# A change to a kernel

A Trainium2 kernel in raw Bass. Each change is traced through the code before it is run; then its result is given, and at the end why.

## The inputs

The reference program's inputs, by name, type and shape:

~~~text
x: float32 [8, 512, 256]
ctx_1024: float32 [8, 64, 256]
mask_BxS2_bf1: bool [8, 64]
mask_Bx1x1xS2_ff1: float32 [8, 1, 1, 64]
mask_SxS2_ik1: int32 [512, 64]
g_xattn: float32 [4]
g_ffn: float32 [4]
L0_xattn_Wq: float32 [256, 256]
L0_xattn_bq: float32 [256]
L0_xattn_Wkv: float32 [256, 512]
L0_xattn_bkv: float32 [512]
L0_xattn_Wo: float32 [256, 256]
L0_xattn_bo: float32 [256]
L0_ffn_gamma_light: float32 [256]
L0_ffn_wq_light: float32 [256, 512]
L0_ffn_wkv_light: float32 [256, 1024]
L0_ffn_wo_light: float32 [512, 256]
L0_ffn_q_routing_token: float32 [256]
L0_ffn_kv_routing_token: float32 [256]
L0_ffn_gamma_heavy: float32 [256]
L0_ffn_wq_heavy: float32 [256, 512]
L0_ffn_wkv_heavy: float32 [1024, 256]
L0_ffn_wo_heavy: float32 [512, 256]
L1_xattn_Wq: float32 [256, 256]
L1_xattn_bq: float32 [256]
L1_xattn_Wk: float32 [256, 256]
L1_xattn_bk: float32 [256]
L1_xattn_Wv: float32 [256, 256]
L1_xattn_bv: float32 [256]
L1_xattn_Wo: float32 [256, 256]
L1_xattn_bo: float32 [256]
L1_ffn_ln_gamma: float32 [256]
L1_ffn_ln_beta: float32 [256]
L1_ffn_fc1_q: int32 [256, 1024]
L1_ffn_fc1_scales: float32 [2, 1024]
L1_ffn_fc1_bias: float32 [1024]
L1_ffn_fc2_q: int32 [1024, 256]
L1_ffn_fc2_scales: float32 [8, 256]
L1_ffn_fc2_bias: float32 [256]
L2_xattn_Wq: float32 [256, 256]
L2_xattn_bq: float32 [256]
L2_xattn_Wk: float32 [256, 256]
L2_xattn_bk: float32 [256]
L2_xattn_Wv: float32 [256, 256]
L2_xattn_bv: float32 [256]
L2_ffn_wf: float32 [256, 256]
L2_ffn_uf: float32 [256, 256]
L2_ffn_bf: float32 [256]
L2_ffn_wi: float32 [256, 256]
L2_ffn_ui: float32 [256, 256]
L2_ffn_bi: float32 [256]
L2_ffn_wc: float32 [256, 256]
L2_ffn_uc: float32 [256, 256]
L2_ffn_bc: float32 [256]
L2_ffn_wo: float32 [256, 256]
L2_ffn_uo: float32 [256, 256]
L2_ffn_bo: float32 [256]
L2_ffn_in_c: float32 [256]
L3_xattn_w_q: float32 [256, 256]
L3_xattn_b_q: float32 [256]
L3_xattn_w_k: float32 [256, 256]
L3_xattn_b_k: float32 [256]
L3_xattn_w_v: float32 [256, 256]
L3_xattn_b_v: float32 [256]
L3_xattn_w_o: float32 [256, 256]
L3_xattn_b_o: float32 [256]
L3_ffn_gate_w: float32 [8, 256]
L3_ffn_rms_w: float32 [256]
L3_ffn_W1: float32 [8, 704, 256]
L3_ffn_W2: float32 [8, 704, 256]
L3_ffn_W3: float32 [8, 256, 704]
~~~

## The kernel

This version passes the check below. Parts that the changes do not touch are left out, as marked.

~~~python
from contextlib import ExitStack
from math import exp
import concourse.bass as bass
from concourse import mybir
import numpy as np
F32 = mybir.dt.float32
BF16 = mybir.dt.bfloat16
I32 = mybir.dt.int32
U8 = mybir.dt.uint8
ALU = mybir.AluOpType
ACT = mybir.ActivationFunctionType
AX_X = mybir.AxisListType.X
P = 128
B, S, D = 8, 512, 256
TB = S // P
NT = B * TB
KD = D // P
SC = 64
# ... lines 19 to 21 left out
G = 4
GR = P // G
# ... lines 24 to 26 left out
NE, DE = 8, 704
KE = -(-DE // P)
HE = DE // 2
# ... lines 30 to 32 left out
def shape_constants():
# ... lines 34 to 36 left out
    row = p % GR
# ... lines 38 to 65 left out
def constant_columns():
    at, cols = 0, {}
# ... lines 68 to 73 left out
CONST_AT, CONST_N = constant_columns()
# ... lines 75 to 85 left out
        self.tensor, self.at, self.end = tensor, first, end
# ... lines 87 to 103 left out
    def mark(self, ins):
        ins.then_inc(self.sem, 1)
        self.k += 1
# ... lines 107 to 111 left out
    def settle(self, back=0):
# ... lines 113 to 116 left out
def flamingo_kernel(nc, T, out, stages):
    ctx = ExitStack()
    with ctx:
# ... lines 120 to 141 left out
        x_all = sb("x_all", [P, NT + TB, D])
        consts = sb("consts", [P, CONST_N])
        ctx2T = sb("ctx2T", [P, KD, B, 2 * SC])
# ... lines 145 to 148 left out
        xn = sb("xn", [P, TB, D])
        xnT = sb("xnT", [P, KD, S])
        stats = sb("stats", [P, TB, 6])
        mean_var = sb("mean_var", [P, TB, 2])
        var_eps = sb("var_eps", [P, TB])
        rstd = sb("rstd", [P, TB])
        moe_small = sb("moe_small", [P, MOE_N])
        PS = ctx.enter_context(nc.psum_tensor("PS", [P, 8, 512], F32))
        def const(name, rows=P):
            at, n = CONST_AT[name]
# ... lines 159 to 167 left out
        x_updated = sem("x_updated")
# ... lines 169 to 176 left out
        for k, name in enumerate(stages):
            s = Names()
            s.name, s.k = name, k
            s.previous = plans[-1] if plans else None
# ... lines 181 to 184 left out
            s.a = Carver(mem, 2 * W_N, 2 * W_N + A_N)
            s.mem = mem
# ... lines 187 to 193 stand in the diff
            s.gate_out = tg[:, 7:8]
            s.gate = tg[:, STAGES.index(name) // 2 + 4 * (STAGES.index(name) % 2):][:, 0:1]
# ... lines 196 to 204 left out
        def dve_layernorm(dve, order, s, i, last_read=None):
# ... lines 206 to 208 left out
            dve.sem_inc(spare, 1)
# ... lines 210 to 212 left out
            dve.tensor_scalar(var_eps[:], mean_var[:, :, 1], LN_EPS, None, ALU.add).then_inc(s.var_ready, 1)
# ... lines 214 to 222 left out
        def ln_variance(dve, order, s):
            order.settle()
            dve.sem_inc(spare, 1)
# ... lines 226 to 228 left out
            dve.tensor_scalar(var_eps[:], mean_var[:, :, 1], LN_EPS, None, ALU.add).then_inc(s.var_ready, 1)
# ... lines 230 to 236 left out
        def stage_start(eng, s):
            if not s.handed:
                eng.wait_ge(x_updated, s.x_before)
            if s.k >= 2:
                eng.wait_ge(sems_cleared, s.k - 1)
                eng.sem_inc(spare, 1)
# ... lines 243 to 246 left out
        def pool_rstd(pool, s, i):
            pool.wait_ge(s.var_ready, i + 1)
            nc.gpsimd.tensor_tensor(rstd[:], var_eps[:], minus_half[:], ALU.pow).then_inc(s.rstd_ready, 1)
# ... lines 250 to 261 left out
        env = Names()
        env.LN_MARKS, env.PS, env.act_copy_xnT, env.const = LN_MARKS, PS, act_copy_xnT, const
        env.ctx2T, env.dve_layernorm, env.ident, env.mean_var = ctx2T, dve_layernorm, ident, mean_var
        env.minus_half, env.nc, env.ones_bf = minus_half, nc, ones_bf
        env.pe_transpose_xn, env.pool_rstd, env.rstd, env.spare = pe_transpose_xn, pool_rstd, rstd, spare
        env.stage_start, env.stats, env.var_eps, env.x_all = stage_start, stats, var_eps, x_all
        env.x_updated, env.xn, env.xnT, env.zeros_ready = x_updated, xn, xnT, zeros_ready
        env.x_loaded = x_loaded
        env.pool_order, env.ln_stats, env.ln_variance, env.ln_apply = pool_order, ln_stats, ln_variance, ln_apply
        def load_x(sp, b):
            sp.dma_start(x_all[:, b * TB:(b + 1) * TB, :], T["x"][b].rearrange("(t p) d -> p t d", p=P)).then_inc(x_loaded[min(b, 2)], 16)
        def clear_sems(sp, k):
# ... lines 274 to 279 stand in the diff
                if k > 0:
                    sp.wait_ge(x_updated, NT * k)
                if k >= 2 and not s.handed:
                    clear_sems(sp, k)
# ... lines 284 to 291 left out
                for later in plans[k + 1:k + 2]:
                    for dst, src in later.first_loads:
                        sp.dma_start(dst, src).then_inc(later.keys_loaded, 16)
                    for dst, src in later.loads:
                        sp.dma_start(dst, src).then_inc(later.weights_loaded, 16)
                    if later.early_sync_program:
                        later.early_sync_program(sp, env, later)
# ... lines 299 to 305 stand in the diff
        @block.gpsimd
        def _(pool):
# ... lines 308 to 315 left out
        def _(act):
# ... lines 317 to 319 left out
            act.dma_start(xn[:], ctx_v).then_inc(ctx_loaded, 16)
# ... lines 321 to 324 left out
            for k in range(KD):
                act.wait_ge(ctx_psum, k + 1)
                src = PS[:, k, :].rearrange("p (b s) -> p b s", s=SC)
                for e in range(2):
                    nc.scalar.activation(ctx2T[:, k, :, e * SC:(e + 1) * SC], src, ACT.Copy).then_inc(ctx_ready, 1)
# ... lines 330 to 333 left out
        def _(dve):
# ... lines 335 to 338 left out
            dve.sem_inc(zeros_ready, 1)
# ... lines 340 to 357 left out
def plan_xattn(s, T, sem, small):
    L = s.name[:2]
    s.rope, s.masked = L == "L0", L in ("L0", "L1")
    take = s.w.take
    s.wq, s.wk, s.wv, s.wo = take(KD, D), take(KD, D), take(KD, D), take(KD, D)
    s.bq, s.bk, s.bv, s.bo = take(KD), take(KD), take(D), take(D)
# ... lines 364 to 384 left out
    s.kT = take(KD, B * SC)
    s.vbd = take(B, D)
    s.max, s.maxT = take(S), take(S)
    take = s.a.take
    s.kbd = take(B, KD, P)
    s.qT = take(3, KD, S)
    s.gbo = take(D)
    s.mean_var, s.var_eps, s.rstd = take(NT, 2), take(NT), take(NT)
# ... lines 393 to 398 stand in the diff
        s.mask_row = take(B * SC // 2).bitcast(BF16)
# ... lines 400 to 407 stand in the diff
        "den_psum", "recip_ready", "o_ready", "y_psum", "biased")}
    s.front = plan_routing(s, T, sem, small) if L == "L3" else None
    s.turns = B + 4 if s.front else B + 2
    s.units = plan_units(s, T, sem, small) if L == "L0" else None
# ... lines 412 to 416 left out
def wait_for(eng, sem, value):
    if not (isinstance(value, int) and value <= 0):
        eng.wait_ge(sem, value)
def all_turns(eng, turn, order=None, marks=0):
# ... lines 421 to 429 left out
    turn(B, 0, ahead=False, drain=True)
BANK_O, BANK_DEN, BANK_M = 4, 5, 6
def xattn_pe(pe, e, s):
    PS, nc = e.PS, e.nc
# ... lines 434 to 442 stand in the diff
            nc.tensor.matmul(PS[:, f, :], e.const("swap"), s.kT[:, f, :], start=True, stop=True)\
                .then_inc(s.sems["swap_psum"], 1)
    def token_values(p):
        wait_for(pe, s.sems["v_ready"], 2 * (p - 1))
        for i in range(2):
            for k in range(KD):
                last = nc.tensor.matmul(PS[:, BANK_O + p % 2, i * D:(i + 1) * D], e.ctx2T[:, k, 2 * p + i, :], s.wv[:, k, :],
# ... lines 450 to 467 left out
    def scores(b, f):
# ... lines 469 to 472 left out
        wait_for(pe, s.sems["exp_ready"], 2 * (b - 1) + f)
# ... lines 474 to 487 stand in the diff
        pe.wait_ge(s.sems["max_ready"], 2 * (b + 1))
        if s.front and b == 0:
            pe.wait_ge(s.sems["v_ready"], B)
        if s.front:
            wait_for(pe, s.sems["recip_ready"], KD * (b - 1) + 1)
        columns = s.max.rearrange("p (c t) -> p t c", t=TB)
        for t in range(TB):
            last = nc.tensor.transpose(PS[:, BANK_DEN if s.front else BANK_M, t * P:(t + 1) * P], columns[:, t, :], e.ident)
        last.then_inc(s.sems["maxT_psum"], 1)
    def scores_of_keys(b, f, after):
        pe.wait_ge(s.sems["maxT_ready"], b + 1)
# ... lines 499 to 505 stand in the diff
        last.then_inc(s.sems["shifted_psum"], 1)
    def values(b, f):
        if b == 0 and f == 0:
            pe.wait_ge(s.sems["v_ready"], B)
        pe.wait_ge(s.sems["exp_ready"], 2 * b + f + 1)
# ... lines 511 to 517 stand in the diff
        wait_for(pe, s.sems["recip_ready"], KD * b + f)
        if s.front:
# ... lines 520 to 525 left out
    def project_out(b, t):
# ... lines 527 to 530 left out
        if t % 2 == 1:
            last.then_inc(s.sems["y_psum"], 1)
# ... lines 533 to 535 left out
    def turn_y(b):
        pe.wait_ge(m.sems["y_ready"], TB * (b + 1))
# ... lines 538 to 558 left out
        nc.tensor.matmul(out, e.const("before"), m.picked[:, TB * NE:(2 * TB + 1) * NE], start=True, stop=False)
# ... lines 560 to 569 left out
    for n in range(s.turns):
        now, before, old, route, place = turn_of(s, n)
# ... lines 572 to 579 left out
        if n + 1 < B:
# ... lines 581 to 586 left out
            wait_for(pe, e.x_updated, s.x_before + TB * (n - 2) if n > 2 else 0)
# ... lines 588 to 605 left out
        def banks_free():
# ... lines 607 to 611 left out
            else:
                wait_for(pe, e.x_updated, s.x_before + TB * min(n - 2, B) if n > 2 else 0)
# ... lines 614 to 649 left out
    u.sum, u.minus_mean, u.ssq, u.rstd, u.n2 = (c.take(NT) for _ in range(5))
# ... lines 651 to 654 left out
    u.sems = {n: sem(f"{s.name}_unit_{n}") for n in ("summed", "mean", "squared", "scaled", "ready", "product", "dot", "dots")}
    u.stored = [sem(f"{s.name}_unit_stored{h}") for h in range(2)]
    return u
def units_sync(sp, e, s):
    u = s.units
    for b in range(EARLY_UNITS):
        if b == 3:
            sp.wait_ge(s.xnT_psum, KD * B)
            sp.wait_ge(u.stored[0], 16)
            sp.dma_start(e.xn[:], u.rows[0]).then_inc(s.next.parts[0].sems["loaded"], 16)
# ... lines 665 to 677 left out
def product(pool, e, u, b):
    pool.wait_ge(u.stored[b % 2], 16 * (b // 2 + 1))
    tiles = u.unit[:, b % 2, :, :]
    e.nc.gpsimd.tensor_tensor(tiles, tiles, u.token.rearrange("p (o d) -> p o d", o=1).broadcast_to([P, TB, D]), ALU.mult)\
        .then_inc(u.sems["product"], 1)
def dots(pool, e, u, b):
    c = slice(b * TB, (b + 1) * TB)
    pool.wait_ge(u.sems["dot"], TB * (b + 1))
# ... lines 686 to 698 stand in the diff
        nc.scalar.activation(e.xnT[:, k, :], PS[:, BANK_M + k, :], ACT.Copy).then_inc(s.xnT_ready, 1)
    def query(b, f):
# ... lines 701 to 703 left out
            wait_for(act, s.sems["swap_psum"], KD * (b + 1))
        nc.scalar.activation(s.raw[:, f, :] if s.rope else s.qT[:, b % 3, f, :], PS[:, BANK_M + f, :], ACT.Identity,
# ... lines 706 to 712 stand in the diff
        nc.scalar.activation(s.maxT, PS[:, BANK_DEN if s.front else BANK_M, :], ACT.Copy).then_inc(s.sems["maxT_ready"], 1)
    m = s.front
# ... lines 715 to 736 left out
    def normalised(b):
# ... lines 738 to 740 left out
        for t in range(TB):
            nc.scalar.activation(m.y_rows[b % Y_BUFS][:, t, 0:D], e.x_all[:, b * TB + t, :], ACT.Identity,
                                 bias=m.shift[:, b % 2, t:t + 1], scale=m.scale[:, b % 2, t:t + 1]).then_inc(m.sems["y_ready"], 1)
    def residual(b):
# ... lines 745 to 749 left out
        act.dma_start(m.T["out"][b * S:(b + 1) * S, :].rearrange("(t p) d -> p t d", p=P),
                      e.x_all[:, b * TB:(b + 1) * TB, :]).then_inc(m.out_stored, 16)
    def apply_norm(b):
        act.wait_ge(m.sems["xn_shift"], b + 1)
        wait_for(act, s.xnT_psum, KD * b)
        for t in range(TB):
            nc.scalar.activation(e.xn[:, t, :], e.x_all[:, b * TB + t, :], ACT.Identity,
                                 bias=m.xn_shift[:, b * TB + t:b * TB + t + 1], scale=s.rstd[:, b * TB + t:b * TB + t + 1]).then_inc(s.ln_ready, 1)
    u = s.units
    def unit_sums(b):
        act.wait_ge(e.x_updated, s.x_before + TB * (b + 1))
# ... lines 761 to 786 left out
    for n in range(s.turns):
        now, before, old, route, place = turn_of(s, n)
# ... lines 789 to 791 left out
        if handed and n == 1:
            act.wait_ge(e.x_updated, s.x_before)
# ... lines 794 to 820 left out
        if route:
            ratios(n - 3)
            copy_ranks(n - 3)
# ... lines 824 to 837 stand in the diff
        order.settle()
        c = slice(b * TB, (b + 1) * TB)
        dve.tensor_scalar(s.var_eps[:, c], s.mean_var[:, c, 1], LN_EPS, None, ALU.add).then_inc(s.var_ready, 1)
    def apply(b):
        dve.wait_ge(s.rstd_ready, b + 1)
# ... lines 843 to 849 stand in the diff
        tail_add(dve, e, handed, 0)
    stats(0)
    if handed:
        tail_sum(dve, e, handed, 1)
    dve.wait_ge(s.keys_loaded, 16 * len(s.first_loads))
    if s.masked:
# ... lines 856 to 865 left out
    dve.wait_ge(s.sems["k_ready"], KD)
# ... lines 867 to 886 left out
    dve.sem_inc(s.sems["keys"], 1)
# ... lines 888 to 913 left out
    def normalise(b, f):
# ... lines 915 to 918 left out
        dve.tensor_tensor(s.o[:, b % 2, f, :], PS[:, BANK_O, :], s.recip, ALU.mult).then_inc(s.sems["o_ready"], 1)
    def add_out(b):
# ... lines 921 to 927 stand in the diff
    if m:
# ... lines 929 to 984 left out
    def norm_stats(b):
        dve.wait_ge(e.x_updated, s.x_before + TB * (b + 1))
# ... lines 987 to 1017 left out
    for n in range(s.turns):
        now, before, old, route, place = turn_of(s, n)
        last = route and n >= B + 2
# ... lines 1021 to 1038 left out
        for b in s.stats_in_turn.get(n, ()):
            stats(b)
# ... lines 1041 to 1043 left out
            place_values(2)
            place_values(3)
# ... lines 1046 to 1051 stand in the diff
            normalise(n - 1, 0)
        if n + 2 < B and not m:
# ... lines 1054 to 1058 left out
def xattn_pool(pool, order, e, s):
    nc = e.nc
    m = s.front
    def xn_scales(b):
        c = slice(b * TB, (b + 1) * TB)
        pool.wait_ge(s.var_ready, b + 1)
        nc.gpsimd.tensor_tensor(s.rstd[:, c], s.var_eps[:, c], e.minus_half[:], ALU.pow).then_inc(s.rstd_ready, 1)
        if m:
            pool.wait_ge(s.rstd_ready, b + 1)
# ... lines 1068 to 1074 stand in the diff
    nc.gpsimd.memset(s.vbd, 0.0).then_inc(s.sems["zeroed"], 1)
    if handed:
        tail_sum_on_pool(pool, e, handed, 2)
        xn_scales(0)
        tail_sum_on_pool(pool, e, handed, 3)
        tail_sum_on_pool(pool, e, handed, 4)
    xn_scales(1)
# ... lines 1082 to 1091 stand in the diff
        order.mark(ins)
        order.settle()
    def norm_powers(b):
        pool.wait_ge(m.sems["norm_var"], b + 1)
        wait_for(pool, m.sems["residual"], TB * (b - 1))
        nc.gpsimd.tensor_tensor(m.rstd[:, b % 2, :, :].rearrange("p c t -> p (c t)"), m.var.rearrange("p c t -> p (c t)"),
                                m.minus_half, ALU.pow).then_inc(m.sems["norm_rstd"], 1)
    def row_ends(b):
        y, par = m.y_rows[b % Y_BUFS], b % 2
        pool.wait_ge(m.sems["share_ready"], b + 1)
        pool.wait_ge(m.sems["y_ready"], TB * (b + 1))
# ... lines 1103 to 1107 left out
        pool.sem_inc(m.sems["meta_ready"], 1)
# ... lines 1109 to 1176 left out
        now, before, old, route, place = turn_of(s, n)
# ... lines 1178 to 1212 left out
    s.sems = {n: sem(f"{s.name}_{n}") for n in (
        "setup", "var2_ready", "rstd2_ready", "hn_ready", "up_psum", "y_ready", "down_psum", "residual")}
    s.looks_ahead = True
    s.pe, s.act, s.dve, s.pool = ffn1_pe, ffn1_act, ffn1_dve, ffn1_pool
def ffn1_pe(pe, e, s):
    PS, nc = e.PS, e.nc
    pe.wait_ge(s.sems["setup"], 1)
    def front(i):
# ... lines 1221 to 1226 left out
                pe.wait_ge(s.sems["y_ready"], KF * i + n - 3)
# ... lines 1228 to 1235 left out
            pe.wait_ge(s.sems["y_ready"], KF * (i + 1))
# ... lines 1237 to 1240 left out
def ffn1_act(act, order, e, s):
    PS, nc = e.PS, e.nc
    act.wait_ge(s.weights_loaded, 16 * len(s.loads))
    def front(i):
# ... lines 1245 to 1254 left out
            nc.scalar.activation(s.yT[:, n, :], PS[:, 2 + n % 4, :], ACT.Silu, bias=s.b1[:, n:n + 1]).then_inc(s.sems["y_ready"], 1)
        front(i + 1)
def ffn1_dve(dve, order, e, s):
    PS = e.PS
# ... lines 1259 to 1264 left out
    def front(i):
        e.dve_layernorm(dve, order, s, i, last_read=(s.sems["residual"], 2 * i))
# ... lines 1267 to 1291 left out
def ffn1_pool(pool, order, e, s):
    nc = e.nc
    pool.wait_ge(s.sems["setup"], 1)
    def front(i):
# ... lines 1296 to 1300 left out
    bias = s.gb2.rearrange("p (o d) -> p o d", o=1).broadcast_to([P, TB, D])
    with pool.Fori(0, B) as i:
        order.turn(i, 1)
        tiles = e.x_all[:, bass.ds(i * TB, TB), :]
# ... lines 1305 to 1314 left out
    s.wq, s.wk, s.wv = take(KD, D), take(KD, D), take(KD, D)
    s.bq, s.bk, s.bv = take(KD), take(KD), take(D)
# ... lines 1317 to 1323 left out
    s.keep, s.bias = take(TB, SC), take(TB, SC)
    s.kT = take(KD, B * SC)
# ... lines 1326 to 1331 left out
    s.probsT = take(TB, P)
    s.sems = {n: sem(f"{s.name}_{n}") for n in (
        "k_psum", "k_ready", "qk_psum", "qk_ready", "v_psum", "v_ready", "setup", "scores", "shifted_ready",
        "exp_ready", "pT_psum", "pT_ready", "out_psum", "scaled")}
    s.pe, s.act, s.dve, s.pool = xattn2_pe, xattn2_act, xattn2_dve, xattn2_pool
def xattn2_pe(pe, e, s):
    PS, nc = e.PS, e.nc
# ... lines 1339 to 1344 left out
    pe.wait_ge(s.sems["k_ready"], KD + 1)
# ... lines 1346 to 1388 left out
    PS, nc = e.PS, e.nc
# ... lines 1390 to 1392 left out
        nc.scalar.activation(s.kT[:, f, :], PS[:, f, :], ACT.Identity, bias=s.bk[:, f:f + 1]).then_inc(s.sems["k_ready"], 1)
# ... lines 1394 to 1411 left out
    PS = e.PS
    dve.wait_ge(s.weights_loaded, 16 * len(s.loads))
    dve.tensor_copy(s.bq_wide, s.bq.rearrange("p (k o) -> p k o", o=1).broadcast_to([P, KD, P])).then_inc(s.sems["k_ready"], 1)
# ... lines 1415 to 1470 left out
    s.wo, s.uo = take(KD, D), take(KD, D)
# ... lines 1472 to 1483 left out
    s.a.at = s.a.end - (NT + TB) * D
    s.own = take(NT, D)
    s.last = take(TB, D)
    s.sems = {n: sem(f"{s.name}_{n}") for n in (
        "gate_psum", "gate_ready", "c_ready", "own_psum", "own_ready", "last_psum", "last_ready", "sum_ready", "pool_sum", "tanh_ready")}
# ... lines 1489 to 1491 left out
    PS, nc = e.PS, e.nc
# ... lines 1493 to 1524 left out
def ffn2_act(act, order, e, s):
    PS, nc = e.PS, e.nc
# ... lines 1527 to 1529 left out
    with act.Fori(0, B) as i:
        act.wait_ge(s.sems["c_ready"], i + 1)
        for g in range(3):
            for m in range(KD):
                act.wait_ge(s.sems["gate_psum"], NG * i + KD * g + m + 1)
                nc.scalar.activation(s.gates[:, g, m, :], PS[:, 2 + KD * g + m, :], ACT.Tanh if g == 2 else ACT.Sigmoid,
                                     bias=s.bg[:, g, m:m + 1]).then_inc(s.sems["gate_ready"], 1)
# ... lines 1537 to 1548 left out
        last = e.PS[:, 2:4, :].rearrange("p b (t d) -> p (b t) d", d=D)
# ... lines 1550 to 1561 left out
def tail_add(dve, e, f, b):
    dve.wait_ge(f.sems["tanh_ready"], b + 1)
    tiles = e.x_all[:, b * TB:(b + 1) * TB, :]
    dve.scalar_tensor_tensor(tiles, f.own[:, b * TB:(b + 1) * TB, :], f.gate, tiles, ALU.mult, ALU.add).then_inc(e.x_updated, TB)
def ffn2_dve(dve, order, e, s):
    PS = e.PS
# ... lines 1568 to 1593 left out
SLOT_ROWS = NE * RE + NE * P
# ... lines 1595 to 1597 left out
    m.T = T
# ... lines 1599 to 1603 left out
    m.stats, m.mean_var = c.take(TB, 6), c.take(TB, 2)
    m.var, m.rstd, m.minus_half, m.minus_gate = c.take(2, TB), c.take(2, 2, TB), c.take(2 * TB), c.take(1)
# ... lines 1606 to 1620 left out
    m.sems = {n: sem(f"{s.name}_{n}") for n in (
        "norm_var", "norm_rstd", "norm_ready", "y_ready", "residual", "yT_psum", "yT_ready", "lr_psum", "lr_ready",
        "xn_shift", "diff_ready", "ratio_ready", "share_ready", "picked", "ranks_psum", "ranks_ready", "slots", "meta_ready")}
# ... lines 1624 to 1636 left out
    s.T = T
    s.front = f = s.previous.front
# ... lines 1639 to 1654 left out
    s.sems = {n: sem(f"{s.name}_{n}") for n in (
        "tiles_ready", "rowT_psum", "rowT_ready", "up_psum", "gate_psum", "silu_ready", "meta_part", "meta_ready",
        "h_ready", "hT_psum", "hT_ready", "y_psum", "y_copied")}
# ... lines 1658 to 1662 left out
def moe_buffers(e, s):
# ... lines 1664 to 1667 left out
    xn = e.xn[:, :, :].rearrange("p t d -> p (t d)")
    m.row = [s.mem[:, 0:ROW_N]] + [xn[:, k * ROW_N:(k + 1) * ROW_N] for k in range(3)]
# ... lines 1670 to 1697 left out
def moe_pe(pe, e, s):
    PS, nc = e.PS, e.nc
# ... lines 1700 to 1709 left out
    def widen(j):
# ... lines 1711 to 1716 left out
        for g in range(2):
            for half in range(2):
                for k in range(KD):
                    at = (g * KD + k) * DE + half * HE
# ... lines 1721 to 1732 left out
    def narrow(j):
# ... lines 1734 to 1736 left out
        for n in range(KE):
            at = 2 * KD * DE + n * D
            last = nc.tensor.matmul(PS[:, 7, 0:D], m.hT[:, j % 2, n, :], w[:, :, at:at + D], start=n == 0, stop=n == KE - 1)
        last.then_inc(s.sems["y_psum"], 1)
# ... lines 1741 to 1753 left out
def moe_act(act, order, e, s):
    PS, nc = e.PS, e.nc
    m = moe_buffers(e, s)
    f = s.front
    def load(j):
# ... lines 1759 to 1765 left out
        row = act.value_load(s.tile_row[0:1, j:j + 1], min_val=0, max_val=SLOT_ROWS - P)
# ... lines 1767 to 1783 left out
        act.wait_ge(s.sems["y_psum"], j + 1)
# ... lines 1785 to 1801 left out
def moe_dve(dve, order, e, s):
    PS = e.PS
# ... lines 1804 to 1816 left out
    def table(a, b):
        shape = [P, b - a, NE]
        starts, tiles, tmp = e.const("slot_start")[:, a:b], m.wide[:, a:b, :], s.tile_tmp[:, a:b]
# ... lines 1820 to 1836 left out
        dve.sem_inc(s.sems["tiles_ready"], 1)
# ... lines 1838 to 1846 left out
    def copy_hidden(j):
        wait_for(dve, s.sems["y_psum"], j)
# ... lines 1849 to 1853 left out
    def weigh(j):
        row, r = m.row[j % 4], slice(j % 4, j % 4 + 1)
# ... lines 1856 to 1859 left out
        dve.tensor_copy(s.token[:, r], row[:, D:D + 1].bitcast(mybir.dt.uint32)).then_inc(s.sems["meta_ready"], 1)
        dve.wait_ge(s.sems["meta_part"], j + 1)
        dve.tensor_tensor(s.weight[:, r], s.part[:, r], row[:, D + 2:D + 3], ALU.add).then_inc(s.sems["meta_ready"], 1)
# ... lines 1863 to 1879 left out
CH, CD = 8, 64
CT = CH * CD // P
NQ = 256
QT = NQ // P
# ... lines 1884 to 1887 left out
def plan_colt(s, T, sem, small):
    s.T = T
    take = s.w.take
    s.wq, s.wk, s.wv, s.wo, s.gamma = [], [], [], [], []
# ... lines 1892 to 1903 left out
    s.kT, s.qT, s.v = take(2, S), take(2, S), take(3, TB, P)
    s.probs, s.probsT = take(2, 2, S), take(2, 2, S)
    s.oT = take(2, CT, S)
# ... lines 1907 to 1912 stand in the diff
    s.hoT = s.earlier.rearrange("p t j -> p (t j)").rearrange("p (i m n) -> p i m n", i=2, m=CT)
    s.loads.append((s.earlier, T["table_earlier"].rearrange("p (t j) -> p t j", t=TB)))
    s.row_scores = s.mem[:, W_N - NT * P:W_N]
    s.forth = s.back, s.mem[:, W_N - NT * P - TB * D:W_N - NT * P].rearrange("p (t d) -> p t d", d=D)
    s.units = u = s.previous.units
# ... lines 1918 to 1920 left out
    s.mean_var, s.per_k = c.take(TB, 2), c.take(1)
    s.shift, s.limit, s.low, s.raise_, s.log = c.take(1), c.take(2), c.take(1), c.take(1), c.take(1)
    s.score, s.rank, s.over = c.take(NT), c.take(NT), c.take(NT)
    s.to_u, s.from_u = c.take(NT).bitcast(mybir.dt.uint32), c.take(NT).bitcast(mybir.dt.uint32)
# ... lines 1925 to 1927 left out
    s.sems = {n: sem(f"{s.name}_{n}") for n in (
        "setup", "sumsq_ready", "rnorm_ready", "unit_ready", "dots_ready", "cd_psum",
        "shifted", "cd_exp", "cd_final", "cd_log", "cd_u", "score_row", "score_psum", "score_ready", "score_stored",
        "scores_spread", "slots_ready",
        "forth_loaded0", "forth_loaded1", "zero_rows", "results_stored", "light_x", "merged")}
    s.scattered_s = [s.own_sem(f"{s.name}_scattered{h}") for h in range(2)]
    s.gathered_s = s.own_sem(f"{s.name}_gathered")
    s.parts = []
    for part in ("light", "heavy"):
        heavy = part == "heavy"
# ... lines 1938 to 1941 left out
        p.heavy, p.sems = heavy, {n: sem(f"{s.name}_{part}_{n}") for n in names}
# ... lines 1943 to 1948 left out
RANK_STEP = SCORE_STEP + 1
RANKS_PER_STEP = 3
# ... lines 1951 to 1953 left out
    for heavy in (False, True):
# ... lines 1955 to 1962 left out
BANK_Y, BANK_OT, BANK_S, BANK_PT = 0, 1, 4, 6
def colt_sync(sp, e, s):
    units = s.T["unit_rows"].rearrange("(b t p) d -> b p t d", p=P, t=TB)
    light, heavy = s.parts
    e.stage_start(sp, s)
    def load_rows(p, batch):
        sp.dma_start(e.xn[:], units[batch]).then_inc(p.sems["loaded"], 16)
    for r in range(NR // (TB * P)):
        sp.dma_start(s.T["routed_out"][r * TB * P:(r + 1) * TB * P, :].rearrange("(t p) d -> p t d", p=P),
                     e.x_all[:, NT:NT + TB, :]).then_inc(s.sems["zero_rows"], 16)
    sp.dma_start(s.T["routed_out"][NR:NR + P, :], e.x_all[:, NT, :]).then_inc(s.sems["zero_rows"], 16)
# ... lines 1974 to 2005 left out
    for i in range(B):
# ... lines 2007 to 2009 left out
        if i + 1 < B:
            scattered(i + 1)
            sp.wait_ge(heavy.sems["qx_psum"], i + 1)
# ... lines 2013 to 2018 stand in the diff
    light, heavy = s.parts
# ... lines 2020 to 2056 left out
    def turn_routed(i):
        pe.wait_ge(heavy.sems["k_ready"], CT * i + 1)
# ... lines 2059 to 2064 left out
    def queries(p, j):
# ... lines 2066 to 2069 left out
        else:
            pe.wait_ge(p.sems["k_ready"], j + 1)
# ... lines 2072 to 2076 left out
    def light_scores(j):
        g = place(light, j)
        light_sems = light.sems
        pe.wait_ge(light_sems["k_ready"], j + 1)
# ... lines 2081 to 2087 left out
    def heavy_scores(u):
        j, qt = u // QT, u % QT
        g = place(heavy, j)
        pe.wait_ge(heavy.sems["k_ready"], j + 1)
# ... lines 2092 to 2107 left out
    def light_values(j):
# ... lines 2109 to 2111 left out
        wait_for(pe, light.sems["oT_ready"], j)
# ... lines 2113 to 2117 left out
    def heavy_values(u):
        j, qt = u // QT, u % QT
# ... lines 2120 to 2122 left out
        if qt == 0 and j == 0:
            pe.wait_ge(light.sems["oT_ready"], LIGHT_STEPS)
        elif qt == 0:
            pe.wait_ge(heavy.sems["oT_ready"], j)
# ... lines 2127 to 2133 left out
    def light_out(n):
        i, t = n // TB, n % TB
        pe.wait_ge(light.sems["oT_ready"], CT * (i + 1))
        wait_for(pe, s.sems["light_x"], n)
        for m in range(CT):
# ... lines 2139 to 2153 stand in the diff
        for t in range(TB):
            last = nc.tensor.transpose(PS[0:B, BANK_Y, t * P:(t + 1) * P], s.units.dots.rearrange("p (b t) -> p t b", t=TB)[:, t, :], e.ident)
# ... lines 2156 to 2160 left out
    for j in range(LIGHT_STEPS):
# ... lines 2162 to 2178 left out
        if j == SCORE_STEP:
            pe.wait_ge(s.sems["light_x"], max(j - Y_LATER, 0))
# ... lines 2181 to 2187 left out
    for u in range(HEAVY_STEPS + 3):
# ... lines 2189 to 2204 left out
        elif u <= HEAVY_STEPS:
            heavy_values(u - 1)
# ... lines 2207 to 2214 stand in the diff
    def place(p, j):
        return j + (LIGHT_STEPS if p.heavy else 0)
# ... lines 2217 to 2234 left out
    def light_exponentials(j):
        par = j % 2
        act.wait_ge(light.sems["max_ready"], j + 1)
        for h in range(2):
            for t in range(TB):
                c = slice(t * P, (t + 1) * P)
                last = nc.scalar.activation(s.probs[:, par, h, c], PS[:, BANK_S + h, c], ACT.Exp,
                                            bias=s.maxes[:, par, TB * h + t:TB * h + t + 1],
# ... lines 2243 to 2250 left out
    def copy_probs(p, u):
        par = (u + (LIGHT_STEPS if p.heavy else 0)) % 2
        act.wait_ge(p.sems["pT_psum"], 2 * u + 1)
        nc.scalar.activation(s.probsT[:, par, 0, :], PS[:, BANK_PT, :], ACT.Copy).then_inc(p.sems["pT_ready0"], 1)
    def copy_light_oT(j):
        act.wait_ge(light.sems["pv_psum"], j + 1)
        nc.scalar.activation(s.oT[:, j // CT % 2, j % CT, :], PS[:, BANK_OT, :], ACT.Copy).then_inc(light.sems["oT_ready"], 1)
    def copy_heavy_oT(j):
        act.wait_ge(heavy.sems["pv_psum"], j + 1)
        nc.scalar.activation(s.hoT[:, j // CT % 2, j % CT, :], PS[:, BANK_OT, 0:NQ], ACT.Copy).then_inc(heavy.sems["oT_ready"], 1)
    def shifted_exp(n):
        act.wait_ge(s.sems["shifted"], n)
        nc.scalar.activation(s.e[0:B, :], s.s[0:B, :], ACT.Exp, bias=s.shift[0:B, :]).then_inc(s.sems["cd_exp"], 1)
# ... lines 2264 to 2295 left out
    for u in range(HEAVY_STEPS + 3):
# ... lines 2297 to 2312 left out
        i, qt = (u - 2 * CT - 1) // (2 * CT), (u - 2 * CT - 1) % (2 * CT)
        if u > 2 * CT and qt < QT:
            act.wait_ge(heavy.sems["y_psum"], QT * i + qt + 1)
            wait_for(act, s.sems["results_stored"], 16 * i)
            nc.scalar.activation(s.hy[:, qt, :], PS[:, BANK_Y, 0:D], ACT.Copy, scale=s.gate).then_inc(heavy.sems["y_ready"], 1)
def colt_dve(dve, order, e, s):
# ... lines 2319 to 2326 left out
    def copy_keys(p, j):
        dve.wait_ge(p.sems["k_psum"], j + 1)
        dve.tensor_copy(s.kT[:, place(p, j) % 2, :], PS[:, BANK[p.heavy, "k", j], :]).then_inc(p.sems["k_ready"], 1)
# ... lines 2330 to 2337 left out
    dve.tensor_scalar(u.n2[:, c], s.mean_var[:, :, 1], LN_EPS, None, ALU.add).then_inc(s.var_ready, 1)
# ... lines 2339 to 2369 left out
    def rank_tile(t):
        row = s.row_scores[:, t // TB * S:(t // TB + 1) * S]
# ... lines 2372 to 2375 left out
    def slots(a, b):
# ... lines 2377 to 2385 left out
        dve.tensor_copy(s.from_u[:, c], s.from_f[:, c]).then_inc(s.sems["slots_ready"], 1)
# ... lines 2387 to 2394 left out
    def copy_probs(p, u):
        par = (u + (LIGHT_STEPS if p.heavy else 0)) % 2
        dve.wait_ge(p.sems["pT_psum"], 2 * u + 2)
        dve.tensor_copy(s.probsT[:, par, 1, :], PS[:, BANK_PT + 1, :]).then_inc(p.sems["pT_ready1"], 1)
# ... lines 2399 to 2408 left out
                .then_inc(heavy.sems["norm_ready"], 1)
    def add_light(n):
# ... lines 2411 to 2421 stand in the diff
        order.mark(dve.tensor_copy(s.s[0:B, :], PS[0:B, BANK_Y, :]))
        order.mark(dve.memset(s.per_k, 1.0 / ROUTE_K))
        step(dve.tensor_reduce(s.shift[0:B, :], PS[0:B, BANK_Y, :], AX_X, ALU.max, negate=True))
# ... lines 2425 to 2432 left out
    for j in range(LIGHT_STEPS):
        routing = j < LIGHT_STEPS // 2 and j % 2 == 1
        ranks = []
        if j >= RANK_STEP:
            at = (j - RANK_STEP) * RANKS_PER_STEP
# ... lines 2438 to 2482 left out
        if j == LIGHT_STEPS // 2 - 1:
            order.settle()
            dve.sem_inc(s.sems["cd_final"], 1)
# ... lines 2486 to 2489 left out
    for u in range(HEAVY_STEPS + 3):
# ... lines 2491 to 2499 left out
        if LIGHT_STEPS + u - Y_LATER < NT:
            add_light(LIGHT_STEPS + u - Y_LATER)
# ... lines 2502 to 2511 stand in the diff
    u, c = s.units, slice((B - 1) * TB, NT)
    pool.wait_ge(s.var_ready, 1)
    nc.gpsimd.tensor_tensor(u.rstd[:, c], u.n2[:, c], e.minus_half[:], ALU.pow).then_inc(s.rstd_ready, 1)
# ... lines 2515 to 2519 left out
    def scatter(n):
# ... lines 2521 to 2524 left out
        at = (B - 1 - i) * TB + t
# ... lines 2526 to 2528 left out
    for j in range(LIGHT_STEPS):
# ... lines 2530 to 2534 left out
        if j >= first:
            for n in range(TB * (j - first), min(TB * (j - first + 1), NT)):
                scatter(n)
    for n in range(TB * (LIGHT_STEPS - first), NT):
# ... lines 2539 to 2551 stand in the diff
    k, n = w.shape
    return np.ascontiguousarray(w.reshape(k // P, P, n).transpose(1, 0, 2).reshape(P, -1))
def cols(b):
    return np.ascontiguousarray(b.reshape(-1, P).T)
def lay_out(i):
# ... lines 2557 to 2559 left out
    for name, a in shape_constants().items():
# ... lines 2561 to 2563 left out
        at, n = CONST_AT[name]
# ... lines 2565 to 2567 left out
    for L in ("L0", "L1"):
        t[f"mask_of_key_{L}"] = np.tile(t[f"mask_{L}"].reshape(B, SC).T, (2, 1))
# ... lines 2570 to 2579 left out
    for part in ("light", "heavy"):
        wkv = i[f"L0_ffn_wkv_{part}"]
        if part == "light":
            wk, wv = wkv[:, :CH * CD], wkv[:, CH * CD:]
        else:
            heads = wkv.reshape(CH, 2, CD, D)
            wk, wv = heads[:, 0].reshape(CH * CD, D).T, heads[:, 1].reshape(CH * CD, D).T
# ... lines 2587 to 2630 left out
~~~

## The check

Each version is built for the chip and then run in the instruction-level simulator with its race detector on. The run must end, and the outputs must be finite and agree with the reference within bounds. A version can fail by a data race, a semaphore race, a deadlock, NaN or inf, wrong values, a read of memory that it has not written, or a refusal by the build. The simulator fills memory that was never written with NaN and refuses most reads of bytes that still belong to an earlier tile. The race detector takes semaphore waits and drains, with what follows from them, as order. Queue order serves between TensorE's matmuls and transposes, except in the row-tile case below; on another engine it does not order a compute instruction's write after an earlier compute instruction's read, whatever the distance. It also counts as data races, when nothing orders them, two engines on one PSUM bank and 32-partition quadrant, reads included; two matmuls from different row tiles of one tiling mode into one bank and quadrant; and two Pool instructions in which different Q7 cores both read or both write the same 16 partitions, the cores being counted from each operand's start partition. A wait on an engine's compute instruction covers its earlier compute instructions. Most reads of SBUF or PSUM bytes last written under another tensor's name are refused, padding included.

## Change 1, to the kernel above

~~~diff
--- before.py
+++ after.py
@@ -187,7 +187,7 @@
             s.x_before = NT * k
             s.weights_loaded = loaded[k]
             s.looks_ahead = s.stores = False
-            s.handed = None
+            s.handed = s.front = None
             s.early_sync_program = s.sync_program = None
             s.first_loads, s.loads = [], []
             s.keys_loaded = sem(f"{name}_keys_loaded") if name.endswith("xattn") and name != "L2_xattn" else None
@@ -274,6 +274,7 @@
             for lo, hi in runs(clears[k]):
                 last = sp.sem_clear(range(lo, hi))
             last.then_inc(sems_cleared, 1)
+        env.clear_sems = clear_sems
         @block.sync
         def _(sp):
             for k, s in enumerate(plans):
@@ -299,7 +300,7 @@
                 if s.sync_program:
                     s.sync_program(sp, env, s)
                 for later in plans[k + 1:k + 2]:
-                    if later.handed:
+                    if later.handed and later.front:
                         for entered in (s.xnT_psum, s.xnT_ready, s.ln_ready, s.rstd_ready):
                             sp.wait_ge(entered, 1)
                         clear_sems(sp, k + 1)
@@ -393,6 +394,8 @@
     s.probsT = take(KD, 4, S)
     s.o = take(2, KD, S)
     s.recip = take(S)
+    if L == "L1":
+        s.a.at = s.previous.back_end
     if s.masked:
         s.keep = take(B * SC)
         s.bias_of_key = take(B)
@@ -400,8 +403,10 @@
         s.ones_row = take(P // 2).bitcast(BF16)
     if s.rope:
         s.raw, s.rot2 = take(KD, S), take(KD, S)
-    s.handed = s.previous if L == "L3" else None
-    s.stats_in_turn = {0: (2,), 1: (3, 4), 2: (5, 6, 7)} if s.handed else {0: (2, 3, 4), 1: (5, 6), 2: (7,)}
+    s.handed = s.previous if L != "L0" else None
+    s.stats_in_turn = {0: (2,), 1: (3, 4), 2: (5, 6, 7)} if L == "L3" else {0: (2, 3, 4), 1: (5, 6), 2: (7,)}
+    s.of_turn = tuple(reversed(range(B))) if L == "L1" else tuple(range(B))
+    s.k_bank = 2 if L == "L1" else 0
     s.sems = {n: sem(f"{s.name}_{n}") for n in (
         "k_psum", "k_ready", "v_psum", "v_ready", "keys", "zeroed", "setup", "q_psum", "q_ready", "swap_psum", "swap_read", "q_roped",
         "scores", "max_ready", "maxT_psum", "maxT_ready", "shifted_psum", "exp_ready", "pv_psum",
@@ -434,9 +439,12 @@
     pe.wait_ge(s.keys_loaded, 16 * len(s.first_loads))
     for f in range(KD):
         for k in range(KD):
-            last = nc.tensor.matmul(PS[:, f, :], s.wk[:, k, f * P:(f + 1) * P], e.ctx2T[:, k, :, 0:SC],
+            last = nc.tensor.matmul(PS[:, s.k_bank + f, :], s.wk[:, k, f * P:(f + 1) * P], e.ctx2T[:, k, :, 0:SC],
                                     start=k == 0, stop=k == KD - 1)
         last.then_inc(s.sems["k_psum"], 1)
+    if s.handed and not s.front:
+        for qt in range(QT):
+            heavy_out(pe, e, s.handed, B - 1, qt)
     if s.rope:
         pe.wait_ge(s.sems["k_ready"], KD)
         for f in range(KD):
@@ -474,14 +482,14 @@
         qT = s.qT[:, b % 3, f, :]
         if s.masked:
             for g in range(G):
-                row = s.mask_row[g * GR:g * GR + 1, :].rearrange("a (o b s) -> a o b s", o=1, s=SC)[:, :, b:b + 1, :]
+                row = s.mask_row[g * GR:g * GR + 1, :].rearrange("a (o b s) -> a o b s", o=1, s=SC)[:, :, s.of_turn[b]:s.of_turn[b] + 1, :]
                 nc.tensor.matmul(PS[:, g, :], s.ones_row[g * GR:g * GR + 1, :],
                                  row.rearrange("a o b s -> a (o b) s").broadcast_to([1, HH, SC]), start=True, stop=False)
         for t in range(TB):
             for g in range(G):
                 r = slice(g * GR, (g + 1) * GR)
                 out = PS[:, g, :].rearrange("p (h t k) -> p h t k", h=2, t=TB)[:, :, t, :]
-                last = nc.tensor.matmul(out, qT[r, t * P:(t + 1) * P], s.kbd[r, b, f, :].rearrange("p (h k) -> p h k", h=2),
+                last = nc.tensor.matmul(out, qT[r, t * P:(t + 1) * P], s.kbd[r, s.of_turn[b], f, :].rearrange("p (h k) -> p h k", h=2),
                                         start=not s.masked, stop=not s.masked or t == TB - 1)
         last.then_inc(s.sems["scores"], 1)
     def turn_max(b):
@@ -499,7 +507,7 @@
         pe.wait_ge(s.sems["max_ready"], after)
         for g in range(G):
             r = slice(g * GR, (g + 1) * GR)
-            nc.tensor.matmul(PS[:, g, :], s.kbd[r, b, f, :], s.qT[r, b % 3, f, :], start=True, stop=False)
+            nc.tensor.matmul(PS[:, g, :], s.kbd[r, s.of_turn[b], f, :], s.qT[r, b % 3, f, :], start=True, stop=False)
         for g in range(G):
             r = slice(g * GR, (g + 1) * GR)
             last = nc.tensor.matmul(PS[:, g, :], s.minus_max[r, f, :], s.maxT[r, :], start=False, stop=True)
@@ -511,7 +519,7 @@
         wait_for(pe, s.sems["o_ready"], KD * b + f)
         for c in range(G):
             at = (G * f + c) * GR
-            last = nc.tensor.matmul(PS[c * GR:(c + 1) * GR, BANK_O, :], s.vbd[:, b, at:at + GR], s.probsT[:, f, c, :],
+            last = nc.tensor.matmul(PS[c * GR:(c + 1) * GR, BANK_O, :], s.vbd[:, s.of_turn[b], at:at + GR], s.probsT[:, f, c, :],
                                     start=True, stop=True)
         last.then_inc(s.sems["pv_psum"], 1)
     def denominators(b, f):
@@ -686,13 +694,13 @@
     e.nc.gpsimd.tensor_tensor(u.dots[:, c], u.raw[:, c], u.norm[:, c], ALU.mult).then_inc(u.sems["dots"], 1)
 def xattn_act(act, order, e, s):
     PS, nc = e.PS, e.nc
-    handed = s.handed
+    handed = s.handed if s.front else None
     if handed:
         tail_tanh(act, e, handed, 0)
     act.wait_ge(s.keys_loaded, 16 * len(s.first_loads))
     for f in range(KD):
         act.wait_ge(s.sems["k_psum"], f + 1)
-        nc.scalar.activation(s.kT[:, f, :], PS[:, f, :], ACT.Identity, bias=s.bk[:, f:f + 1]).then_inc(s.sems["k_ready"], 1)
+        nc.scalar.activation(s.kT[:, f, :], PS[:, s.k_bank + f, :], ACT.Identity, bias=s.bk[:, f:f + 1]).then_inc(s.sems["k_ready"], 1)
     def copy_xnT(b, k):
         act.wait_ge(s.xnT_psum, KD * b + k + 1)
         wait_for(act, s.sems["q_psum"], KD * b)
@@ -706,7 +714,7 @@
                              bias=s.bq[:, f:f + 1]).then_inc(s.sems["q_ready"], 1)
     def exponentials(b, f):
         act.wait_ge(s.sems["shifted_psum"], 2 * b + f + 1)
-        bias = dict(bias=s.bias_of_key[:, b:b + 1]) if s.masked else {}
+        bias = dict(bias=s.bias_of_key[:, s.of_turn[b]:s.of_turn[b] + 1]) if s.masked else {}
         nc.scalar.activation(s.probsT[:, f, :, :], PS[:, 0:G, :], ACT.Exp, **bias).then_inc(s.sems["exp_ready"], 1)
     def copy_max(b):
         act.wait_ge(s.sems["maxT_psum"], b + 1)
@@ -824,14 +832,14 @@
             residual(n - 3)
 def xattn_dve(dve, order, e, s):
     PS = e.PS
-    handed = s.handed
+    handed = s.handed if s.front else None
     def stats(b):
         if s.k == 0:
             dve.wait_ge(e.x_loaded[min(b, 2)], 16 * (B - 2) if b >= 2 else 16)
         if handed:
             dve.wait_ge(e.x_updated, s.x_before - NT + TB * (b + 1))
         for t in range(TB):
-            order.mark(dve.bn_stats(e.stats[:, t, :], e.x_all[:, b * TB + t, :]))
+            order.mark(dve.bn_stats(e.stats[:, t, :], e.x_all[:, s.of_turn[b] * TB + t, :]))
         order.settle()
         for t in range(TB):
             order.mark(dve.bn_aggr(s.mean_var[:, b * TB + t, :], e.stats[:, t, :]))
@@ -843,7 +851,7 @@
         wait_for(dve, s.xnT_psum, KD * b)
         for t in range(TB):
             n = b * TB + t
-            dve.tensor_scalar(e.xn[:, t, :], e.x_all[:, n, :], s.mean_var[:, n, 0:1], s.rstd[:, n:n + 1],
+            dve.tensor_scalar(e.xn[:, t, :], e.x_all[:, s.of_turn[b] * TB + t, :], s.mean_var[:, n, 0:1], s.rstd[:, n:n + 1],
                               ALU.subtract, ALU.mult).then_inc(s.ln_ready, 1)
     if handed:
         tail_sum(dve, e, handed, 0)
@@ -921,7 +929,7 @@
         dve.wait_ge(s.sems["biased"], b + 1)
         for t in range(TB):
             dve.wait_ge(s.sems["y_psum"], 2 * b + t // 2 + 1)
-            tile = e.x_all[:, b * TB + t, :]
+            tile = e.x_all[:, s.of_turn[b] * TB + t, :]
             dve.scalar_tensor_tensor(tile, PS[:, BANK_M + 1 - t // 2, (t % 2) * D:(t % 2 + 1) * D], s.gate, tile, ALU.mult, ALU.add)\
                 .then_inc(e.x_updated, 1)
     m = s.front
@@ -1046,6 +1054,10 @@
         if handed and n == 0:
             for b in range(3, B):
                 tail_add(dve, e, handed, b)
+        if s.handed and not handed and n == 0:
+            add_back(dve, e, s.handed, B - 1)
+            dve.wait_ge(s.handed.sems["merged"], TB * B)
+            dve.sem_inc(e.x_updated, NT)
         if s.rope and n + 1 < B:
             rotate(n + 1)
         if before:
@@ -1068,7 +1080,7 @@
             order.mark(nc.gpsimd.tensor_tensor(m.xn_shift[:, c], s.mean_var[:, c, 0], s.rstd[:, c], ALU.mult))
             order.settle()
             nc.gpsimd.tensor_scalar(m.xn_shift[:, c], m.xn_shift[:, c], -1.0, None, ALU.mult).then_inc(m.sems["xn_shift"], 1)
-    handed = s.handed
+    handed = s.handed if m else None
     if not handed:
         xn_scales(0)
     nc.gpsimd.memset(s.max, 0.0).then_inc(s.sems["zeroed"], 1)
@@ -1082,10 +1094,12 @@
     if handed:
         for b in range(5, B):
             tail_sum_on_pool(pool, e, handed, b)
+    if s.handed and not handed:
+        gather_back(pool, e, s.handed, B - 1)
     pool.wait_ge(s.sems["setup"], 1)
     def add_bias(b):
         pool.wait_ge(s.ln_ready, TB * (b + 1))
-        tiles = e.x_all[:, b * TB:(b + 1) * TB, :]
+        tiles = e.x_all[:, s.of_turn[b] * TB:(s.of_turn[b] + 1) * TB, :]
         nc.gpsimd.tensor_tensor(tiles, tiles, s.gbo.rearrange("p (o d) -> p o d", o=1).broadcast_to([P, TB, D]),
                                 ALU.add).then_inc(s.sems["biased"], 1)
     def step(ins):
@@ -1907,6 +1921,7 @@
     s.hq_rows, s.hxT = take(QT, D), take(KD, NQ)
     s.hy = take(QT, D)
     s.back = take(TB, D)
+    s.back_end = s.a.at
     assert s.a.at <= s.a.end - TB * S
     s.a.at = s.a.end - TB * S
     s.earlier = s.a.take(TB, S)
@@ -2013,6 +2028,30 @@
             load_routed(i + 1)
         sp.wait_ge(heavy.sems["y_ready"], QT * (i + 1))
         sp.dma_start(out[B - 1 - i], s.hy).then_inc(s.sems["results_stored"], 16)
+        if i == B - 2:
+            e.clear_sems(sp, s.k + 1)
+def heavy_out(pe, e, s, i, qt):
+    heavy = s.parts[1]
+    if i == 0 and qt == 0:
+        pe.wait_ge(s.sems["light_x"], NT)
+    pe.wait_ge(heavy.sems["oT_ready"], CT * (i + 1))
+    wait_for(pe, heavy.sems["y_ready"], QT * i + qt)
+    for m in range(CT):
+        last = e.nc.tensor.matmul(e.PS[:, BANK_Y, 0:D], s.hoT[:, i % 2, m, qt * P:(qt + 1) * P], s.wo[1][:, m, :],
+                                  start=m == 0, stop=m == CT - 1)
+    last.then_inc(heavy.sems["y_psum"], 1)
+def add_back(dve, e, s, i):
+    dve.wait_ge(s.gathered_s, 16 * TB * (i + 1))
+    for t in range(TB):
+        tile = e.x_all[:, (B - 1 - i) * TB + t, :]
+        dve.tensor_tensor(tile, tile, s.back[:, t, :], ALU.add).then_inc(s.sems["merged"], 1)
+def gather_back(pool, e, s, i):
+    pool.wait_ge(s.sems["results_stored"], 16 * (i + 1))
+    wait_for(pool, s.sems["merged"], TB * i)
+    for t in range(TB):
+        at = (B - 1 - i) * TB + t
+        e.nc.gpsimd.indirect_dma_start(s.back[:, t, :], None, s.T["routed_out"],
+                                       bass.IndirectOffsetOnAxis(s.from_u[:, at:at + 1], 0)).then_inc(s.gathered_s, 16)
 def colt_pe(pe, e, s):
     PS, nc = e.PS, e.nc
     pe.wait_ge(s.sems["setup"], 2 * 3 * KD)
@@ -2139,15 +2178,6 @@
             last = nc.tensor.matmul(PS[:, BANK_Y, 0:D], s.oT[:, i % 2, m, t * P:(t + 1) * P], s.wo[0][:, m, :],
                                     start=m == 0, stop=m == CT - 1)
         last.then_inc(light.sems["y_psum"], 1)
-    def heavy_out(i, qt):
-        if i == 0 and qt == 0:
-            pe.wait_ge(s.sems["light_x"], NT)
-        pe.wait_ge(heavy.sems["oT_ready"], CT * (i + 1))
-        wait_for(pe, heavy.sems["y_ready"], QT * i + qt)
-        for m in range(CT):
-            last = nc.tensor.matmul(PS[:, BANK_Y, 0:D], s.hoT[:, i % 2, m, qt * P:(qt + 1) * P], s.wo[1][:, m, :],
-                                    start=m == 0, stop=m == CT - 1)
-        last.then_inc(heavy.sems["y_psum"], 1)
     def turn_dots():
         pe.wait_ge(s.units.sems["dots"], EARLY_UNITS)
         pe.wait_ge(s.sems["dots_ready"], 1)
@@ -2207,8 +2237,8 @@
         if LIGHT_STEPS + u - Y_LATER < NT:
             light_out(LIGHT_STEPS + u - Y_LATER)
         i, qt = (u - 2 * CT - 1) // (2 * CT), (u - 2 * CT - 1) % (2 * CT)
-        if u > 2 * CT and qt < QT:
-            heavy_out(i, qt)
+        if u > 2 * CT and qt < QT and i < B - 1:
+            heavy_out(pe, e, s, i, qt)
 def colt_act(act, order, e, s):
     PS, nc = e.PS, e.nc
     light, heavy = s.parts
@@ -2411,11 +2441,6 @@
         dve.wait_ge(light.sems["y_psum"], n + 1)
         tile = e.x_all[:, n, :]
         dve.scalar_tensor_tensor(tile, PS[:, BANK_Y, 0:D], s.gate, tile, ALU.mult, ALU.add).then_inc(s.sems["light_x"], 1)
-    def add_back(i):
-        dve.wait_ge(s.gathered_s, 16 * TB * (i + 1))
-        for t in range(TB):
-            tile = e.x_all[:, (B - 1 - i) * TB + t, :]
-            dve.tensor_tensor(tile, tile, s.back[:, t, :], ALU.add).then_inc(s.sems["merged"], 1)
     def spread_dots():
         dve.wait_ge(s.sems["cd_psum"], 1)
         dve.wait_ge(u.stored[0], 16 * B // 2)
@@ -2502,10 +2527,7 @@
         if u % (2 * CT) == 2 * CT - 1 and u > 2 * CT:
             if u // (2 * CT) == 1:
                 dve.wait_ge(s.sems["light_x"], NT)
-            add_back(u // (2 * CT) - 1)
-    add_back(B - 1)
-    dve.wait_ge(s.sems["merged"], TB * B)
-    dve.sem_inc(e.x_updated, NT)
+            add_back(dve, e, s, u // (2 * CT) - 1)
 def colt_pool(pool, order, e, s):
     nc = e.nc
     light, heavy = s.parts
@@ -2539,13 +2561,8 @@
         scatter(n)
     for h in range(2):
         pool.wait_ge(s.scattered_s[h], 16 * NT // 2)
-    for i in range(B):
-        pool.wait_ge(s.sems["results_stored"], 16 * (i + 1))
-        wait_for(pool, s.sems["merged"], TB * i)
-        for t in range(TB):
-            at = (B - 1 - i) * TB + t
-            nc.gpsimd.indirect_dma_start(s.back[:, t, :], None, s.T["routed_out"],
-                                         bass.IndirectOffsetOnAxis(s.from_u[:, at:at + 1], 0)).then_inc(s.gathered_s, 16)
+    for i in range(B - 1):
+        gather_back(pool, e, s, i)
 PLAN = {"L0_xattn": plan_xattn, "L1_xattn": plan_xattn, "L3_xattn": plan_xattn, "L1_ffn": plan_ffn1,
         "L2_xattn": plan_xattn2, "L2_ffn": plan_ffn2, "L3_ffn": plan_moe, "L0_ffn": plan_colt}
 def rows(w):
~~~

### Trace

1. The hunks, in order.
- `s.front` gets the default None. `clear_sems` enters `env`, and SP's early clear after a sync program now also asks for `later.front`.
- The plan: for L1, `s.a.at` jumps to colt's `back_end` after `recip`. `handed` is set for L1 and L3. `of_turn` is reversed for L1, and `k_bank` is 2 for L1.
- PE: the key matmuls use banks 2 and 3, then come two `heavy_out` calls. Mask row, `kbd` and `vbd` are indexed by `of_turn`.
- ACT, DVE and Pool: local `handed` is None without a front. `bias_of_key` and the `x_all` tiles go through `of_turn`.
- DVE turn 0 takes `add_back(B-1)`, the `merged` wait and `sem_inc(x_updated, NT)`. Pool takes `gather_back(B-1)`.
- Colt: SP clears at `i == B - 2`. Three helpers now stand at module level, and the last batch leaves colt's PE, DVE and Pool code.

2. Names. `heavy_out`, `add_back` and `gather_back` use `e.nc`, `e.PS`, `e.x_all`, `s.parts`, `s.back`, `s.from_u`, `s.T` and `s.hoT`, all set by the plan or env. `env.clear_sems` is assigned before the block runs. Colt is k = 1, so its clear is `clears[2]`. `s.front = None` does not break L3, whose plan overwrites it.

3. Are the semaphores cleared exactly once for stage 2? SP at k = 2 has `if k >= 2 and not s.handed`, false for L1. The late branch asks for `later.front`, which L1 lacks. The colt clear therefore is the only one. `stage_start` for k = 2 waits `sems_cleared >= 1`, and this gives 1. Stage 2's loads were issued at k = 1 before the clear in the old code as well, so the load semaphores cannot be in that range.

4. Is the clear ordered after all stage 0 waits? SP has passed `heavy.y_ready >= QT*7 = 14`. ACT signalled that after PE's `y_psum`. PE by then had waited `light_x` NT, a DVE signal after `spread_dots` and its `u.stored` wait. Pool's scatters follow its unit work, and SP's own `scattered(i + 1)` follows them. The exact ranges of `clears` are left out, but the last visible users of the unit semaphores precede this point.

5. Deadlock by hand. Take CT = 4, QT = 2, 64 heavy steps and u up to 66. In PE, i = 6 falls on u = 57 and 58. i = 7 falls on u = 65 and 66 and is now skipped. ACT keeps its i = 7 copies inside colt and waits `y_psum` 15 and 16. PE leaves colt, waits `sems_cleared`, which depends only on `y_ready` 14, runs four key matmuls after `keys_loaded`, then `heavy_out(7, 0)` waiting `y_ready` 14 and `heavy_out(7, 1)` waiting 15. ACT supplies 15 between them. No key-copy by ACT is needed before those calls, so ACT being late does not close a cycle.

6. The rest of that chain: ACT gives `y_ready` 16, SP stores batch 0 and `results_stored` reaches 128. Pool waits 128 and `merged` 28. DVE's colt `add_back` calls occur at u = 15, 23, ..., 63, i = 0..6, giving 28. Before its gather Pool does `xn_scales(0)` and `xn_scales(1)`, needing `stats(0)` and `stats(1)`. `stats(0)` is printed ahead of DVE's key wait, while the place of `stats(1)` is left out, and the old Pool order had the same need ahead of `setup`. DVE in turn 0 then waits `gathered_s` 512. `biased` is waited for only in `add_out`, in a later turn. No cycle appears.

7. x ordering. Does `stats` read tiles still being merged? `stats(0)` reads batch 7, written by `add_back(0)`. Gather 1 waited `merged` 4 and DVE waited gather 1's semaphore, so that write is covered. In turn 0, positions 2, 3 and 4 are batches 5, 4 and 3, covered by later gathers. In turn 1, positions 5 and 6 are batches 2 and 1. Batch 1 was written by `add_back(6)`, covered by turn 0's wait for `merged` 32. Position 7, batch 0, is read in turn 2 after the same wait. This closes the same-engine read after write, which the Trainium skill (VectorE) says queue position does not.

8. `x_updated`: DVE adds 32 in turn 0, reaching 64 before any `add_out` adds 1. The PE waits of `x_before + TB*(n-2)` keep their meaning. SP at k = 2 waits 64 before it loads stage 3 weights over colt's half, so `wo[1]` lives until its last read.

9. Space in the `a` region, in fp32 columns. Colt's printed takes: kT 1024, qT 1024, v 1536, probs 2048, probsT 2048, oT 4096, hence 11776; hq_rows and hxT to 12800; hy to 13312; back to 14336. L1: kbd 2048, qT to 5120, gbo to 5376, statistics to 5504, probsT to 9600, o to 11648, recip to 12160. All of that is below hy at 12800. The masks start at 14336 and need about 512 + 8 + 256 + 64 = 840, ending near 15176. `hoT` occupies the last 2048 columns. A_N is left out, so the gap cannot be totalled. This is the weakest point.

10. Early writes over colt's low columns. DVE's fill of `kbd` covers colt kT and qT; it comes after DVE's own last `pT_psum` wait of 128 in colt. PE's last score reads precede that transpose. `mean_var` at 5376 lies in old probs, whose last PE read is also covered by 128. The `vbd` and `max` memsets in the weight half may meet `row_scores` and `forth`. DVE has finished ranking, and Pool itself waited `scattered_s`. ACT's qT and probsT writes follow PE products of L1, hence PE's old reads.

11. PSUM. Key matmuls write banks 2 and 3 after PE has consumed every colt key, query and value copy. Bank 0 stays with `heavy_out`; ACT's copy precedes its L1 `q_ready`. The wait at the head of `scores` is left out, but it consumes ACT's query. The Trainium skill (PSUM) makes a shared bank and quadrant a collision, and the move from bank 0 to bank 2 avoids exactly the copy of `hy`.

12. Reversed batches. `kbd`, mask row, `vbd`, bias, stats source, apply source, bias add and output add all take `of_turn[b]`. The per-position arrays `mean_var`, `rstd` and qT keep b consistently. `values(0, 0)` waits `v_ready >= B`, so batch 7's values are placed. `kbd` is filled in left-out lines under one printed `keys` signal.

13. Forecast: no fault is found. The riskiest access is DVE's merge of batch 0 inside L1. It is closed by `dve.wait_ge(s.handed.sems["merged"], TB * B)` and the unchanged hy and back columns. The residual doubt is the unseen A_N and the clear range.

Verdict before the run: it passes the check (chance of passing: 75 in 100).

### Result

The version passed the check. It also gave the right result on a Trainium2 chip.

## Why change 1 passed

A near version failed with a semaphore race:

~~~text
SemaphoreRace: DVE (I-10138) increments semaphore 169:L3_ffn_tiles_ready from 0 to 1 but is not ordered after SP (I-290), which cleared it: on hardware the increment may land before that and be discarded.
~~~

From that version to this one:

~~~diff
--- before.py
+++ after.py
@@ -301,5 +301,5 @@
                     s.sync_program(sp, env, s)
                 for later in plans[k + 1:k + 2]:
-                    if later.front:
+                    if later.handed and later.front:
                         for entered in (s.xnT_psum, s.xnT_ready, s.ln_ready, s.rstd_ready):
                             sp.wait_ge(entered, 1)
~~~

The easiest place to break is SP's clear at a handover, which must run once per stage. `stage_start` opens stage k on `sems_cleared >= k - 1`, a bare count. L1 is cleared in `colt_sync` by `e.clear_sems(sp, s.k + 1)`. L3_xattn is cleared by the early branch. Every other stage from k = 2 is cleared by `if k >= 2 and not s.handed`.

L3_ffn (k = 7) has a front, `s.front = f = s.previous.front`, but by the default `s.handed = s.front = None` and the printed lines of its plan it has no handed stage. With `if later.front:` SP clears its semaphores early while at k = 6, then again on reaching k = 7. The counts become 5 after k = 6, 6 after the early extra clear and 7 after the second. DVE in L3_ffn waits for 6, so it may start before the second clear. That fits DVE's increment of `L3_ffn_tiles_ready` not being ordered after SP (I-290). The message does not say which clear I-290 is; the second is likely.

`if later.handed and later.front:` is true for L3_xattn only: L1 has no front and L3_ffn is not handed. Clears then number exactly 6. The deciding rule, that an increment must be ordered after the clear, is in the message; the count comes from the code. The near version on a chip: not run.

The trace in hindsight. The forecast was right. Step 3 came closest, but counted clears only for stage 2; it never asked what the condition does for L3_ffn, the near version's fault.

Step 5, "which depends only on `y_ready` 14", is false: at i = 6 SP also calls `scattered(7)` and waits `qx_psum` 7 before that clear. Step 11, "avoids exactly the copy of `hy`", is false: the f = 1 keys also leave bank 1, `BANK_OT`, where ACT's last heavy oT copy may be pending.

Steps 4, 6, 9, 10, 11 and 12 rested partly on left-out lines: the clear ranges, the place of `stats(1)`, A_N and earlier takes, the `kbd` fill, the wait heading `scores`. The pass settles the doubts on A_N and the clear range for this check, and the chip result was right.

To carry over. When a change adds another place that clears semaphores behind a counted signal such as `sems_cleared`, evaluate the guards of all clearing places for every stage, and check that each stage is cleared once before its count is reached.
